# A change to a kernel

A Trainium2 kernel in raw Bass. Each change is traced through the code before it is run; then its result is given, and at the end why.

## The inputs

From the reference program:

~~~python
kernel_name = 'mk_decoder_postln_d1_seqx_r4_81af96'
~~~

The reference program's inputs, by name, type and shape:

~~~text
x: float32 [4, 512, 512]
ctx_2048: float32 [4, 512, 512]
L0_attn_W_K: float32 [16, 128, 512]
L0_attn_W_Q: float32 [16, 128, 512]
L0_attn_W_V: float32 [16, 128, 512]
L0_attn_W_O: float32 [512, 2048]
L0_xattn_gamma: float32 []
L0_ffn_W_g: float32 [2048, 512]
L0_ffn_W_u: float32 [2048, 512]
L0_ffn_W_d: float32 [512, 2048]
~~~

## The kernel

This version passes the check below. Parts that the changes do not touch are left out, as marked.

~~~python
import math
from contextlib import ExitStack
import numpy as np
import concourse.bass as bass
from concourse import mybir
F32 = mybir.dt.float32
F32R = mybir.dt.float32r
BF16 = mybir.dt.bfloat16
ALU = mybir.AluOpType
ACT = mybir.ActivationFunctionType
AX = mybir.AxisListType
P = 128
B, S, D = 4, 512, 512
H, DH = 16, 128
XH, XD = 8, 64
HID = 2048
NT = S // P
NC = D // P
NHT = HID // P
SPLIT = ((0, 0), (0, 1), (1, 0))
# ... lines 21 to 25 left out
class Norm:
    def __init__(self, ctx, nc, name):
        sb = lambda n, shape: ctx.enter_context(nc.sbuf_tensor(f"{name}_{n}", shape, F32))
# ... lines 29 to 32 left out
        sem = lambda n: ctx.enter_context(nc.semaphore(f"{name}_{n}"))
# ... lines 34 to 38 left out
def wait_apart(eng, k, sem, value):
    if not isinstance(value, int):
        if eng.engine not in k.wait_value:
            k.wait_value[eng.engine] = eng.alloc_register("wait_value")
        eng.reg_mov(k.wait_value[eng.engine], value)
        value = k.wait_value[eng.engine]
    eng.wait_ge(k.ready, 1)
    eng.wait_ge(sem, value)
def start_at_one(nc, k, *sems):
    for sem in sems:
        nc.vector.memset(k.unused[:, k.started:k.started + 1], 0.0).then_inc(sem, 1)
        k.started += 1
# ... lines 51 to 54 left out
        last = nc.vector.bn_stats(norm.stats[:, t, :], x)
# ... lines 56 to 58 left out
        last = nc.vector.bn_aggr(norm.mv[:, t, :], norm.stats[:, t, :])
# ... lines 60 to 65 left out
        last = nc.vector.tensor_scalar(outs[t], x, norm.mv[:, t, 0:1], norm.rstd[:, t:t + 1],
                                       ALU.subtract, ALU.mult)
# ... lines 68 to 71 left out
def attention(nc, x_in, wk, wq, wv, wo, wg, wu, wd, acc, wT_ffn, k, norm):
# ... lines 73 to 100 left out
    NPAIR = P * NT * (NT + 1) // 2
    S_BANK = [(0, 0), (0, P), (1, 0), (2, 0)]
    PT_GROUPS = [(0,), (1,), (2, 3)]
    with ExitStack() as ctx:
        sb = lambda n, shape, dt=F32: ctx.enter_context(nc.sbuf_tensor(n, shape, dt))
        sem = lambda n: ctx.enter_context(nc.semaphore(n))
        xT = [sb(f"xT_{p}", [P, NC, B * S], F32R) for p in ("hi", "lo")]
        raw = {n: sb(f"raw_{n}", [P, D]) for n in ("wk", "wq", "wv", "wo")}
        wT = {n: [sb(f"{n}T_{p}", [P, D], F32R) for p in ("hi", "lo")] for n in raw}
        kT = [sb(f"kT_{p}", [P, S], F32R) for p in ("hi", "lo")]
        qT = [sb(f"qT_{p}", [P, S], F32R) for p in ("hi", "lo")]
        vT = sb("vT", [P, S])
        v = [sb(f"v_{p}", [P, S], F32R) for p in ("hi", "lo")]
        probs = sb("probs", [P, NPAIR])
        raw_ffn = sb("raw_ffn", [P, 2, D])
        sign_ffn = sb("sign_ffn", [P, 2, D], BF16)
        pT = [sb(f"pT_{p}", [P, NPAIR], F32R) for p in ("hi", "lo")]
        zT = [sb(f"zT_{p}", [P, S], F32R) for p in ("hi", "lo")]
        low = sb("neg_max", [P, 2, NT])
        total = sb("prob_sum", [P, 2, NT])
        recip = sb("prob_recip", [P, 2, NT])
        banks = [ctx.enter_context(nc.psum_tensor(f"attn_bank{i}", [P, 512], F32)) for i in range(8)]
        proj_bank, score_bank, o_bank, z_bank = banks[0:2], banks[2:5], banks[5:7], banks[7]
# ... lines 124 to 131 left out
        scores_full, logits_ready, exp_done = sem("scores_full"), sem("logits_ready"), sem("exp_done")
        recip_ready = sem("recip_ready")
        pt_full, pt_hi, pt_lo = sem("pt_full"), sem("pt_hi"), sem("pt_lo")
        z_full, z_hi, z_lo = sem("z_full"), sem("z_hi"), sem("z_lo")
# ... lines 136 to 143 left out
        def wait_bank(pe, h, b, name, last):
            i = ORDER[last].index((b, name)) - 2
            if i >= 0:
                pb, pn = ORDER[last][i]
                if pn in WHOLE:
                    pe.wait_ge(proj_hi, full_count(h, pb, pn, last))
                else:
                    pe.wait_ge(proj_lo, lo_count(h, pb, pn, last))
            else:
                pe.wait_ge(proj_lo, h * LO_HEAD + (LO_START + i + 1))
        dest = {"k": kT, "q": qT, "v": v, **wT}
        with nc.Block() as block:
            @block.sync
            def _(sp):
# ... lines 158 to 176 left out
                def next_ffn(h, last):
                    sp.wait_ge(signed, h * 2 + 1)
                    load_d(h)
                    if not last:
                        sp.wait_ge(signed, h * 2 + 2)
                        load_gu(h + 1)
                load_gu(0)
                with sp.Fori(0, H - 2) as h:
                    next_ffn(h, False)
                    sp.wait_ge(proj_full, full_count(h, 2, "wv", False))
                    for n, w in (("wk", wk), ("wq", wq), ("wv", wv)):
                        sp.dma_start(raw[n][:], w[bass.ds(h + 2, 1), :, :].rearrange("o h d -> (o h) d")).then_inc(qkv_loaded, 16)
                    sp.wait_ge(proj_full, full_count(h, B - 1, "wo", False))
                    sp.dma_start(raw["wo"][:].rearrange("p (c f) -> p c f", f=DH),
                                 wo_v[:, :, bass.ds((h + 2) * DH, DH)]).then_inc(wo_loaded, 16)
# ... lines 192 to 198 left out
            def _(pe):
# ... lines 200 to 216 left out
                def scores():
                    for t in range(NT):
                        bank, col = S_BANK[t]
# ... lines 220 to 222 left out
                        if t > 0:
                            last.then_inc(scores_full, 1)
# ... lines 225 to 253 left out
                def step(h, b, last):
                    more = not (last and b == B - 1)
                    nb = (b + 1) % B
# ... lines 257 to 263 left out
                    pe.wait_ge(exp_done, i * NT + NT)
                    for g, js in enumerate(PT_GROUPS):
                        for j in js:
                            for t in range(j, NT):
                                at = pt_at[j] - pt_at[js[0]] + (t - j) * P
                                lt = nc.tensor.transpose(score_bank[g][:, at:at + P],
                                                         probs[:, s_at[t] + j * P:s_at[t] + (j + 1) * P], k.ident[:])
                        lt.then_inc(pt_full, 1)
# ... lines 272 to 279 left out
                    if b < 2:
# ... lines 281 to 283 left out
                        bank = bank_of(b, name, last)[:].bitcast(BF16)
                        for m in range((2, 1)[b]):
                            for c in range(NC):
                                at = (m * NC + c) * P
                                lt = nc.tensor.transpose(bank[:, at:at + P], sign_ffn[:, m, c * P:(c + 1) * P], k.ident16[:])
                        lt.then_inc(proj_full, 1)
# ... lines 290 to 295 left out
                    for j in range(NT):
                        if j < len(PT_GROUPS):
                            pe.wait_ge(pt_lo, i * len(PT_GROUPS) + (j + 1))
# ... lines 299 to 303 left out
                    last_mm.then_inc(z_full, 1)
# ... lines 305 to 328 left out
            def _(act):
                def hi(out, bank, cols, done):
                    nc.scalar.copy(out, bank[:, 0:cols]).then_inc(done, 1)
                def exps(i, par):
                    for t in range(NT):
                        cols = slice(s_at[t], s_at[t] + (t + 1) * P)
                        act.wait_ge(logits_ready, i * NT + (t + 1))
                        nc.scalar.activation(probs[:, cols], probs[:, cols], ACT.Exp, bias=low[:, par, t:t + 1], scale=-1.0,
                                             accum_out=total[:, par, t:t + 1]).then_inc(exp_done, 1)
# ... lines 338 to 349 left out
                def step(h, b, last):
                    more = not (last and b == B - 1)
                    i = h * B + b
                    if b < 2:
                        act.wait_ge(ffn_loaded, h * 48 + (32, 48)[b])
                        if b == 1:
                            act.wait_ge(proj_full, full_count(h, 0, "ffn_gu", last))
                        n = (2, 1)[b]
                        nc.scalar.activation(sign_ffn[:, 0:n, :], raw_ffn[:, 0:n, :], ACT.Sign).then_inc(signed, 1)
                    if more:
                        group(h, b, "k", last)
                        group(h, b, "q", last)
                    for g, js in enumerate(PT_GROUPS):
                        act.wait_ge(pt_full, i * len(PT_GROUPS) + (g + 1))
                        cols = sum(P * (NT - j) for j in js)
                        hi(pT[0][:, pt_at[js[0]]:pt_at[js[0]] + cols], score_bank[g], cols, pt_hi)
                    if more:
                        group(h, b, "vT", last)
                    if b == 2 and not last:
                        for name in ("wk", "wq", "wv"):
                            group(h, b, name, last)
                    if b == 0:
                        act.wait_ge(proj_full, full_count(h, b, "ffn_gu", last))
                        bank = bank_of(b, "ffn_gu", last)[:].bitcast(BF16).rearrange("p (m c f) -> p m c f", m=2, f=P)
                        nc.scalar.copy(gT[:, :, bass.ds(h * P, P)], bank[:, 0, :, :])
                        nc.scalar.copy(uT[:, :, bass.ds(h * P, P)], bank[:, 1, :, :]).then_inc(proj_hi, 1)
                    if b == 1:
                        act.wait_ge(proj_full, full_count(h, b, "ffn_d", last))
                        nc.scalar.copy(dT[:, bass.ds(h * D, D)], bank_of(b, "ffn_d", last)[:].bitcast(BF16)[:, 0:D]).then_inc(proj_hi, 1)
                    act.wait_ge(z_full, i + 1)
                    hi(zT[0][:], z_bank, S, z_hi)
                    if more:
                        exps(i + 1, (b + 1) % 2)
                        group(h, b, "v", last)
                    if b == B - 1 and not last:
                        group(h, b, "wo", last)
                with act.Fori(0, H - 1) as h:
                    for b in range(B):
                        step(h, b, False)
                for b in range(B):
                    step(H - 1, b, True)
            @block.vector
            def _(dve):
                def lo(parts, bank, at, cols, done):
                    nc.vector.tensor_tensor(parts[1][:, at:at + cols], bank[:, 0:cols], parts[0][:, at:at + cols].bitcast(F32),
                                            ALU.subtract).then_inc(done, 1)
                def rows_of_scores(i, par):
                    for t in range(NT):
                        bank, col = S_BANK[t]
                        wait_apart(dve, k, scores_full, i * 3 + (bank + 1))
                        n = (t + 1) * P
                        nc.vector.tensor_tensor_reduce(
                            out=probs[:, s_at[t]:s_at[t] + n], in0=score_bank[bank][:, col:col + n],
                            in1=k.mask[:, S - n:S], scale=-SCALE, scalar=3.0e38, op0=ALU.add, op1=ALU.min,
                            accum_out=low[:, par, t:t + 1]).then_inc(logits_ready, 1)
                start_at_one(nc, k, o_added)
                for t in range(B * NT):
                    dve.wait_ge(xt_hi, t + 1)
                    cols = slice(t * P, (t + 1) * P)
                    nc.vector.tensor_tensor(xT[1][:, :, cols], X_BANK[t % len(X_BANK)][:].rearrange("p (c n) -> p c n", n=P),
                                            xT[0][:, :, cols].bitcast(F32), ALU.subtract).then_inc(xt_lo, 1)
                for n, name in enumerate(START):
                    if name == "v":
                        rows_of_scores(0, 0)
                    if name != "vT":
                        dve.wait_ge(proj_hi, n + 1)
                        lo(dest[name], proj_bank[n % 2], 0, 512, proj_lo)
                def group(h, b, name, last):
                    dve.wait_ge(proj_hi, full_count(h, b, name, last))
                    lo(dest[name], bank_of(b, name, last), 0, 512, proj_lo)
                def step(h, b, last):
                    more = not (last and b == B - 1)
                    i = h * B + b
                    par = b % 2
                    if more:
                        group(h, b, "k", last)
                        group(h, b, "q", last)
                    dve.wait_ge(exp_done, i * NT + NT)
                    nc.vector.reciprocal(recip[:, par, :], total[:, par, :]).then_inc(recip_ready, 1)
                    for g, js in enumerate(PT_GROUPS):
                        dve.wait_ge(pt_hi, i * len(PT_GROUPS) + (g + 1))
                        lo(pT, score_bank[g], pt_at[js[0]], sum(P * (NT - j) for j in js), pt_lo)
                    if b == 2 and not last:
                        for name in ("wk", "wq", "wv"):
                            group(h, b, name, last)
                    dve.wait_ge(z_hi, i + 1)
                    lo(zT, z_bank, 0, S, z_lo)
                    if more:
                        rows_of_scores(i + 1, (b + 1) % 2)
                    dve.wait_ge(recip_ready, i + 1)
                    for t in range(NT):
                        dve.wait_ge(o_full, i * NT + (t + 1))
                        nc.vector.scalar_tensor_tensor(out=acc[:, b * NT + t, :], in0=O_BANK[t][:], scalar=recip[:, par, t:t + 1],
                                                       in1=acc[:, b * NT + t, :], op0=ALU.mult, op1=ALU.add).then_inc(o_added, 1)
                    if more:
                        group(h, b, "v", last)
                    if b == B - 1 and not last:
                        group(h, b, "wo", last)
                    if last:
                        dve.wait_ge(o_added, i * NT + (NT + 1))
                        tiles = [acc[:, b * NT + t, :] for t in range(NT)]
                        norm_stats(nc, dve, k, norm, tiles, LN_EPS, b, first=(b == 0))
                        norm_apply(nc, dve, norm, tiles, tiles, b)
                with dve.Fori(0, H - 1) as h:
                    for b in range(B):
                        step(h, b, False)
                for b in range(B):
# ... lines 457 to 482 stand in the diff
        x_hi, x_lo = sem("xn_hi"), sem("xn_lo")
        vt_full, vt_hi, vt_lo = sem("xvt_full"), sem("xvt_hi"), sem("xvt_lo")
        scores_full, max_ready, exp_done = sem("xscores_full"), sem("xmax_ready"), sem("xexp_done")
# ... lines 486 to 518 stand in the diff
                    nc.gpsimd.tensor_scalar(cp[par][0][:], twice[par][:], 1.0, 1.0, ALU.mult, ALU.mult).then_inc(cp_hi, 1)
# ... lines 520 to 707 stand in the diff
    with ExitStack() as ctx:
        sb = lambda n, shape, dt=F32: ctx.enter_context(nc.sbuf_tensor(n, shape, dt))
        sem = lambda n: ctx.enter_context(nc.semaphore(n))
        wdT = sb("wdT_f32r", [P, NHT * D], F32R)
        xhat = sb("xhat", [P, NT, D])
        scaled = sb("scaled", [P, NT, D])
        xq = sb("xq", [P, NT, D], BF16)
        xqT = sb("xqT", [P, NC, S], BF16)
        amax = sb("amax", [P, NT])
        steps = sb("levels_per_unit", [P, NT])
        step_next = sb("quant_step_next", [P, NT])
        step_now = sb("quant_step_now", [P, NT])
        spread = sb("spread_step", [P, NT, P])
        row_step = sb("row_step", [P, S])
        gate = [sb(f"gate{i}", [P, S]) for i in range(2)]
        silu = [sb(f"silu{i}", [P, S]) for i in range(2)]
        prod = [sb(f"prod{i}", [P, S]) for i in range(2)]
        pT = [[sb(f"prod{i}_{p}", [P, S], F32R) for p in ("hi", "lo")] for i in range(2)]
        g_bank = [ctx.enter_context(nc.psum_tensor(f"g_bank{i}", [P, 512], F32)) for i in range(2)]
        u_bank = [ctx.enter_context(nc.psum_tensor(f"u_bank{i}", [P, 512], F32)) for i in range(2)]
        y_bank = [ctx.enter_context(nc.psum_tensor(f"y_bank{i}", [P, 512], F32)) for i in range(4)]
        amax_ready, steps_a, steps_ready, scaled_ready, spread_ready = (
            sem("amax_ready"), sem("quant_recip"), sem("steps_ready"), sem("scaled_ready"), sem("spread_ready"))
        wd_ready = sem("wd_ready")
        xq_ready, step_kept = sem("xq_ready"), sem("step_kept")
        row_full, row_ready = sem("row_full"), sem("row_ready")
        xqt_full, xqt_ready = sem("xqt_full"), sem("xqt_ready")
        gu_full, gate_ready, silu_ready, prod_ready = sem("gu_full"), sem("gate_ready"), sem("silu_ready"), sem("prod_ready")
        p_hi, p_lo, down_done = sem("p_hi"), sem("p_lo"), sem("down_done")
        y_full, y_added, stored = sem("y_full"), sem("y_added"), sem("stored")
        N2_STATS, N2_APPLY, NQ_STATS, NQ_APPLY, STEPS, SCALED, QUANTISE, SPREAD = 3, 5, 6, 8, 9, 10, 11, 12
        N3_STATS, N3_APPLY = 0, 2
        X_BANKS = (g_bank[0], u_bank[0])
        def tiles_of(b):
            return [acc[:, bass.ds(b * NT + t, 1), :].rearrange("p o d -> p (o d)") for t in range(NT)]
        with nc.Block() as block:
            @block.sync
            def _(sp):
                with sp.Fori(0, B) as b:
                    sp.wait_ge(norm3.done, b + 1)
                    sp.dma_start(out_v[:, bass.ds(b * NT, NT), :], acc[:, bass.ds(b * NT, NT), :]).then_inc(stored, 16)
                sp.wait_ge(stored, 16 * B)
            @block.gpsimd
            def _(pool):
                def split_lo(b, t):
                    i = t % 2
                    pool.wait_ge(p_hi, b * NHT + (t + 1))
                    nc.gpsimd.tensor_tensor(pT[i][1][:], prod[i][:], pT[i][0][:].bitcast(F32), ALU.subtract).then_inc(p_lo, 1)
                norm_gpsimd(nc, pool, norm2, k.minus_half, 0)
                norm_gpsimd(nc, pool, norm_q, k.minus_half, 0)
                def batch(b, first, last):
                    for t in range(NHT):
                        if t == N3_STATS and not first:
                            norm_gpsimd(nc, pool, norm3, k.minus_half, b - 1)
                        split_lo(b, t)
                        if t == N2_STATS - 1 and not last:
                            norm_gpsimd(nc, pool, norm2, k.minus_half, b + 1)
                        if t == NQ_STATS - 1 and not last:
                            norm_gpsimd(nc, pool, norm_q, k.minus_half, b + 1)
                batch(0, True, False)
                with pool.Fori(1, B - 1) as b:
                    batch(b, False, False)
                batch(B - 1, False, True)
                norm_gpsimd(nc, pool, norm3, k.minus_half, B - 1)
            @block.tensor
            def _(pe):
                def turn_x(b, first):
# ... lines 775 to 777 left out
                    for c in range(NC):
                        bank = X_BANKS[c // 2][:].bitcast(BF16)
                        for t in range(NT):
                            at = c % 2 * S + t * P
                            last = nc.tensor.transpose(bank[:, at:at + P], xq[:, t, c * P:(c + 1) * P], k.ident16[:])
# ... lines 783 to 815 left out
                def batch(b, first, last):
                    pe.wait_ge(xqt_ready, b * 2 + 2)
                    pe.wait_ge(row_ready, b + 1)
                    gate_up(b, 0)
                    gate_up(b, 1)
                    for t in range(NHT):
                        if t + 2 < NHT:
                            gate_up(b, t + 2)
                        if t == NHT - 2 and not last:
                            turn_x(b + 1, False)
                        down(b, t, first)
                        if t == NHT - 2 and not last:
                            spread_steps(b + 1)
# ... lines 829 to 833 left out
            def _(act):
                def keep_xqT(b):
                    for c in range(2):
                        act.wait_ge(xqt_full, b * 2 + (c + 1))
                        nc.scalar.copy(xqT[:, 2 * c:2 * c + 2, :],
                                       X_BANKS[c][:].bitcast(BF16).rearrange("p (c n) -> p c n", n=S)).then_inc(xqt_ready, 1)
                def keep_steps(b):
                    act.wait_ge(row_full, b + 1)
                    nc.scalar.copy(row_step[:], g_bank[0][:]).then_inc(row_ready, 1)
                for t in range(NHT):
                    nc.scalar.copy(wdT[:, t * D:(t + 1) * D], dT[:, t * D:(t + 1) * D]).then_inc(wd_ready, 1)
                keep_xqT(0)
                keep_steps(0)
                def hi(b, t):
# ... lines 848 to 851 left out
                    nc.scalar.copy(pT[i][0][:], prod[i][:]).then_inc(p_hi, 1)
                def batch(b, last):
                    for t in range(NHT):
                        i = t % 2
                        act.wait_ge(gate_ready, b * NHT + (t + 1))
                        nc.scalar.activation(silu[i][:], gate[i][:], ACT.Silu).then_inc(silu_ready, 1)
                        if t >= 1:
                            hi(b, t - 1)
                    if not last:
                        keep_xqT(b + 1)
                    hi(b, NHT - 1)
                    if not last:
                        keep_steps(b + 1)
# ... lines 865 to 868 left out
            def _(dve):
# ... lines 870 to 880 left out
                def quant_steps(b, first):
# ... lines 882 to 884 left out
                    nc.vector.tensor_reduce(amax[:], xhat[:], AX.X, ALU.max, apply_absolute_value=True).then_inc(amax_ready, 1)
                    dve.wait_ge(amax_ready, b + 1)
                    nc.vector.tensor_scalar(step_next[:], amax[:], 1.0 / 127.0, None, ALU.mult)
                    nc.vector.reciprocal(steps[:], amax[:]).then_inc(steps_a, 1)
                    dve.wait_ge(steps_a, b + 1)
                    nc.vector.tensor_scalar(steps[:], steps[:], 127.0, None, ALU.mult).then_inc(steps_ready, 1)
# ... lines 891 to 924 left out
                def product(b, t):
# ... lines 926 to 929 left out
                    nc.vector.tensor_tensor(prod[i][:], u_bank[i][:], silu[i][:], ALU.mult).then_inc(prod_ready, 1)
                def batch(b, first, last):
# ... lines 932 to 936 left out
                    for t in range(NHT):
                        i = t % 2
                        dve.wait_ge(gu_full, b * NHT + (t + 1))
                        nc.vector.tensor_tensor(gate[i][:], g_bank[i][:], row_step[:], ALU.mult).then_inc(gate_ready, 1)
# ... lines 941 to 967 left out
                    for t in range(NT):
                        dve.wait_ge(y_full, b * NT + (t + 1))
                        nc.vector.scalar_tensor_tensor(out=tiles[t], in0=y_bank[t][:], scalar=step_now[:, t:t + 1],
                                                       in1=tiles[t], op0=ALU.mult, op1=ALU.add).then_inc(y_added, 1)
# ... lines 972 to 977 left out
class Constants:
    def __init__(self, ctx, nc):
        sb = lambda n, shape, dt=F32: ctx.enter_context(nc.sbuf_tensor(n, shape, dt))
        self.ident = sb("ident", [P, P])
# ... lines 982 to 1004 left out
def decoder_layer(nc, x, context, wk, wq, wv, wo, gamma, wg, wu, wd, out):
    with ExitStack() as ctx:
        acc = ctx.enter_context(nc.sbuf_tensor("acc", [P, B * NT, D], F32))
# ... lines 1008 to 1033 left out
~~~

## The check

Each version is built for the chip and then run in the instruction-level simulator with its race detector on. The run must end, and the outputs must be finite and agree with the reference within bounds. A version can fail by a data race, a semaphore race, a deadlock, NaN or inf, wrong values, a read of memory that it has not written, or a refusal by the build. The simulator fills memory that was never written with NaN and refuses most reads of bytes that still belong to an earlier tile. The race detector takes semaphore waits and drains, with what follows from them, as order. Queue order serves between TensorE's matmuls and transposes, except in the row-tile case below; on another engine it does not order a compute instruction's write after an earlier compute instruction's read, whatever the distance. It also counts as data races, when nothing orders them, two engines on one PSUM bank and 32-partition quadrant, reads included; two matmuls from different row tiles of one tiling mode into one bank and quadrant; and two Pool instructions in which different Q7 cores both read or both write the same 16 partitions, the cores being counted from each operand's start partition. A wait on an engine's compute instruction covers its earlier compute instructions. Most reads of SBUF or PSUM bytes last written under another tensor's name are refused, padding included.

## Change 1, to the kernel above

~~~diff
--- before.py
+++ after.py
@@ -457,26 +457,29 @@
                     step(H - 1, b, True)
                 dve.wait_ge(norm.done, B)
 def cross_attention(nc, ctx_in, gamma_in, acc, k):
+    S_AHEAD, PT_AHEAD = 10, NT - 2
     ctx_v = ctx_in.rearrange("b (t p) d -> p (b t) d", p=P)
     XSCALE = 1.0 / math.sqrt(XD)
+    ITEMS, UNITS = B * XH, B * XH * NT
+    PAIRS = XH // 2
     with ExitStack() as ctx:
         sb = lambda n, shape, dt=F32: ctx.enter_context(nc.sbuf_tensor(n, shape, dt))
         sem = lambda n: ctx.enter_context(nc.semaphore(n))
         gamma = sb("gamma", [P, 1])
-        nat = sb("ctx_rows", [P, NT, D])
+        nat = sb("ctx_rows", [P, PAIRS, D])
         twice = [sb(f"ctx_twice{i}", [P, D]) for i in range(2)]
-        val = [sb(f"val_{p}", [P, NT, NT, 4, XD], F32R) for p in ("hi", "lo")]
+        val = [sb(f"val_{p}", [P, NT, PAIRS, 4, XD], F32R) for p in ("hi", "lo")]
         xs = [sb(f"xs{i}", [P, D], F32R) for i in range(2)]
         cp = [[sb(f"cp{i}_{p}", [P, D], F32R) for p in ("hi", "lo")] for i in range(2)]
-        probs = [sb(f"xprobs{i}", [P, NT, S]) for i in range(2)]
+        probs = [sb(f"xprobs{i}", [P, NT, S]) for i in range(4)]
         pT = [sb(f"xpT_{p}", [P, NT, S], F32R) for p in ("hi", "lo")]
-        negmax = sb("xneg_max", [P, 2, NT])
-        total = sb("xprob_sum", [P, 2, NT])
-        recip = sb("xprob_recip", [P, 2, NT])
-        banks = [ctx.enter_context(nc.psum_tensor(f"x_bank{i}", [P, 512], F32)) for i in range(7)]
-        pt_bank, score_bank, z_bank = banks[0:4], banks[4:6], banks[6]
+        negmax = sb("xneg_max", [P, 4, NT])
+        total = sb("xprob_sum", [P, 4, NT])
+        recip = sb("xprob_recip", [P, 4, NT])
+        banks = [ctx.enter_context(nc.psum_tensor(f"x_bank{i}", [P, 512], F32)) for i in range(8)]
+        pt_bank, score_bank, z_bank = banks[0:4], banks[4:6], banks[6:8]
         gamma_loaded = sem("gamma_loaded")
-        nat_loaded = sem("ctx_loaded")
+        nat_loaded = [sem(f"ctx_loaded{p}") for p in range(PAIRS)]
         twice_loaded = [sem(f"ctx_twice_loaded{i}") for i in range(2)]
         zeroed = sem("x_zeroed")
         cp_hi, cp_ready = sem("cp_hi"), sem("cp_ready")
@@ -486,33 +489,67 @@
         recip_ready, probs_ready = sem("xrecip_ready"), sem("xprobs_ready")
         pt_full, pt_hi, pt_lo = sem("xpt_full"), sem("xpt_hi"), sem("xpt_lo")
         z_full, z_added = sem("xz_full"), sem("xz_added")
+        def ahead(b, h, d):
+            return b + (h + d) // XH, (h + d) % XH
+        def exists(n, limit):
+            return not isinstance(n, int) or 0 <= n < limit
+        def wait_count(eng, sem, value):
+            if not isinstance(value, int) or value > 0:
+                eng.wait_ge(sem, value)
+        def values_follow(b, h):
+            return h % 2 == 1 and exists(b + 1, B)
+        def s_slot(u):
+            return u + u // (2 * NT)
+        def v_slot(pair):
+            return s_slot(2 * NT * pair + 2 * NT - 1) + 1
+        assert s_slot(XH * NT) % 2 == 0
+        def batches(eng, step):
+            for h in range(XH):
+                step(-1, h)
+            with eng.Fori(0, B - 1) as b:
+                for h in range(XH):
+                    step(b, h)
+            for h in range(XH):
+                step(B - 1, h)
         with nc.Block() as block:
             @block.sync
             def _(sp):
-                sp.dma_start(gamma[:], gamma_in[None, :].to_broadcast([P, 1])).then_inc(gamma_loaded, 16)
                 def load_twice(b, h):
                     for half in range(2):
                         sp.dma_start(twice[h % 2][half * XD:(half + 1) * XD, :],
                                      ctx_in[bass.ds(b, 1), h * XD:(h + 1) * XD, :].rearrange("o r d -> (o r) d")).then_inc(twice_loaded[h % 2], 16)
+                def load_values(b, pair):
+                    sp.dma_start(nat[:, pair, :], ctx_v[:, bass.ds(b * NT + pair, 1), :].rearrange("p o d -> p (o d)")).then_inc(nat_loaded[pair], 16)
                 load_twice(0, 0)
-                sp.dma_start(nat[:], ctx_v[:, 0:NT, :]).then_inc(nat_loaded, 16)
+                for pair in range(2):
+                    load_values(0, pair)
                 load_twice(0, 1)
-                def batch(b, last):
+                for pair in range(2, PAIRS):
+                    load_values(0, pair)
+                sp.dma_start(gamma[:], gamma_in[None, :].to_broadcast([P, 1])).then_inc(gamma_loaded, 16)
+                for pair in range(PAIRS):
+                    sp.wait_ge(vt_full, pair + 1)
+                    load_values(1, pair)
+                def step(b, h):
+                    m = b * XH + h
+                    nb, nh = ahead(b, h, 6)
+                    if exists(m + 6, ITEMS) and exists(m + 4, ITEMS):
+                        wait_count(sp, cp_ready, m + 5)
+                        load_twice(nb, nh)
+                    if h % 2 == 1 and not isinstance(b, int):
+                        sp.wait_ge(vt_full, (b + 1) * PAIRS + (h // 2 + 1))
+                        load_values(b + 2, h // 2)
+                for h in range(XH):
+                    step(-1, h)
+                with sp.Fori(0, B - 2) as b:
                     for h in range(XH):
-                        if not (last and h + 2 >= XH):
-                            sp.wait_ge(cp_ready, b * XH + (h + 1))
-                            load_twice(b if h + 2 < XH else b + 1, (h + 2) % XH)
-                        if h == 0 and not last:
-                            sp.wait_ge(vt_full, b * NT + NT)
-                            sp.dma_start(nat[:], ctx_v[:, bass.ds((b + 1) * NT, NT), :]).then_inc(nat_loaded, 16)
-                with sp.Fori(0, B - 1) as b:
-                    batch(b, False)
-                batch(B - 1, True)
+                        step(b, h)
+                for h in range(XH):
+                    step(B - 2, h)
+                for h in range(XH):
+                    step(B - 1, h)
             @block.gpsimd
             def _(pool):
-                for p in range(2):
-                    last = nc.gpsimd.memset(val[p][:].bitcast(F32), 0.0)
-                last.then_inc(zeroed, 1)
                 def split_context(b, h):
                     par = h % 2
                     wait_apart(pool, k, twice_loaded[par], b * (16 * XH) + 32 * (h // 2 + 1))
@@ -520,188 +557,175 @@
                     pool.wait_ge(cp_hi, b * XH + (h + 1))
                     nc.gpsimd.tensor_tensor(cp[par][1][:], twice[par][:], cp[par][0][:].bitcast(F32),
                                             ALU.subtract).then_inc(cp_ready, 1)
-                def normalise(m, par):
-                    wait_apart(pool, k, recip_ready, m + 1)
-                    for t in range(NT):
-                        nc.gpsimd.tensor_scalar(probs[par][:, t, :], probs[par][:, t, :], recip[:, par, t:t + 1], 1.0,
-                                                ALU.mult, ALU.mult).then_inc(probs_ready, 1)
-                split_context(0, 0)
-                split_context(0, 1)
-                normalise(0, 0)
-                pool.wait_ge(scores_full, NT)
-                split_context(0, 2)
-                def step(b, h, last):
+                def step(b, h):
                     m = b * XH + h
-                    if not (last and h == XH - 1):
-                        normalise(m + 1, (h + 1) % 2)
-                    if not (last and h + 3 >= XH):
-                        wait_apart(pool, k, scores_full, m * NT + 2 * NT)
-                        split_context(b if h + 3 < XH else b + 1, (h + 3) % XH)
-                with pool.Fori(0, B - 1) as b:
-                    for h in range(XH):
-                        step(b, h, False)
-                for h in range(XH):
-                    step(B - 1, h, True)
+                    if exists(m + 4, ITEMS):
+                        if exists(m + 2, ITEMS):
+                            wait_apart(pool, k, scores_full, m * NT + 3 * NT)
+                        split_context(*ahead(b, h, 4))
+                    if exists(m + 2, ITEMS):
+                        wait_apart(pool, k, recip_ready, m + 3)
+                        q = (h + 2) % 4
+                        for t in range(NT):
+                            nc.gpsimd.tensor_scalar(probs[q][:, t, :], probs[q][:, t, :], recip[:, q, t:t + 1], 1.0,
+                                                    ALU.mult, ALU.mult).then_inc(probs_ready, 1)
+                batches(pool, step)
             @block.tensor
             def _(pe):
-                def transpose_values(b):
-                    pe.wait_ge(nat_loaded, b * 16 + 16)
+                def transpose_values(b, h, u):
+                    pair = h // 2
+                    bank = score_bank[v_slot(pair) % 2]
+                    pe.wait_ge(nat_loaded[pair], b * 16 + 32)
+                    wait_count(pe, exp_done, u + S_AHEAD)
                     for j in range(NT):
-                        for t in range(NT):
-                            last = nc.tensor.transpose(pt_bank[j][:, t * P:(t + 1) * P], nat[:, t, j * P:(j + 1) * P], k.ident[:])
-                        last.then_inc(vt_full, 1)
-                def scores_tile(m, h, t):
+                        last = nc.tensor.transpose(bank[:, j * P:(j + 1) * P], nat[:, pair, j * P:(j + 1) * P], k.ident[:])
+                    last.then_inc(vt_full, 1)
+                def scores_tile(b, h, j, v):
+                    u = h * NT + j
+                    wait_bank(b, u, v)
+                    nb, nh = ahead(b, h, (j + S_AHEAD) // NT)
+                    t = (j + S_AHEAD) % NT
+                    if t == 0:
+                        pe.wait_ge(cp_ready, nb * XH + (nh + 1))
+                        pe.wait_ge(x_lo, nb * XH + (nh + 1))
                     for p in range(2):
-                        last = nc.tensor.matmul(score_bank[t % 2][:], xs[h % 2][:, t * P:(t + 1) * P], cp[h % 2][p][:],
+                        last = nc.tensor.matmul(score_bank[s_slot(u) % 2][:], xs[nh % 2][:, t * P:(t + 1) * P], cp[nh % 2][p][:],
                                                 start=(p == 0), stop=(p == 1))
                     last.then_inc(scores_full, 1)
-                pe.wait_ge(zeroed, 1)
-                transpose_values(0)
-                for h in range(2):
-                    pe.wait_ge(x_lo, h + 1)
-                    pe.wait_ge(cp_ready, h + 1)
-                    for t in range(NT):
-                        if h * NT + t >= 2:
-                            pe.wait_ge(exp_done, h * NT + t - 1)
-                        scores_tile(h, h, t)
-                def step(b, h, last):
+                def wait_bank(b, u, v):
+                    if isinstance(v, int) and v < 2:
+                        pe.wait_ge(vt_lo, v + 1)
+                    elif u % (2 * NT) == 0:
+                        pe.wait_ge(exp_done, v)
+                    elif u % (2 * NT) == 1:
+                        if isinstance(b, int) and b == B - 1 and u > 1:
+                            pe.wait_ge(exp_done, v - 2)
+                        else:
+                            pe.wait_ge(vt_lo, (b + 1) * PAIRS + u // (2 * NT))
+                    else:
+                        pe.wait_ge(exp_done, v - 1)
+                def step(b, h):
                     m = b * XH + h
                     par, pair = h % 2, h // 2
-                    if h == 0:
-                        pe.wait_ge(vt_lo, b * NT + NT)
-                    pe.wait_ge(probs_ready, m * NT + NT)
                     for j in range(NT):
-                        for t in range(NT):
-                            lt = nc.tensor.transpose(pt_bank[j][:, t * P:(t + 1) * P], probs[par][:, t, j * P:(j + 1) * P], k.ident[:])
-                        lt.then_inc(pt_full, 1)
-                    more = not (last and h + 2 >= XH)
-                    if more:
-                        pe.wait_ge(cp_ready, m + 3)
-                        pe.wait_ge(x_lo, m + 3)
-                    for j in range(NT):
-                        if more:
-                            pe.wait_ge(exp_done, m * NT + (NT + j + 3))
-                            scores_tile(m + 2, h + 2, j)
-                        if j == 0 and par == 0:
-                            pe.wait_ge(z_added, b * (XH // 2) + (pair + 1))
-                        pe.wait_ge(pt_lo, m * NT + (j + 1))
-                        for n, (vp, pp) in enumerate(SPLIT):
-                            lt = nc.tensor.matmul(z_bank[:], val[vp][:, j, pair, 2 * par:2 * par + 2, :].rearrange("p a d -> p (a d)"),
-                                                  pT[pp][:, j, :], start=(par == 0 and j == 0 and n == 0),
-                                                  stop=(par == 1 and j == NT - 1 and n == 2))
-                    if par == 1:
-                        lt.then_inc(z_full, 1)
-                    if h == XH - 1 and not last:
-                        transpose_values(b + 1)
+                        u = m * NT + j
+                        if exists(u + PT_AHEAD, UNITS):
+                            nh = ahead(b, h, (j + PT_AHEAD) // NT)[1]
+                            jt = (j + PT_AHEAD) % NT
+                            if jt == 0:
+                                pe.wait_ge(probs_ready, u + PT_AHEAD + NT)
+                            for t in range(NT):
+                                lt = nc.tensor.transpose(pt_bank[jt][:, t * P:(t + 1) * P],
+                                                         probs[nh % 4][:, t, jt * P:(jt + 1) * P], k.ident[:])
+                            lt.then_inc(pt_full, 1)
+                        if exists(u + S_AHEAD, UNITS):
+                            scores_tile(b, h, j, u + S_AHEAD)
+                        if exists(u, UNITS):
+                            if j == 0 and par == 0:
+                                pe.wait_ge(z_added, b * PAIRS + (pair + 1))
+                                pe.wait_ge(vt_lo, b * PAIRS + (pair + 1))
+                            pe.wait_ge(pt_lo, u + 1)
+                            for n, (vp, pp) in enumerate(SPLIT):
+                                lt = nc.tensor.matmul(z_bank[pair % 2][:], val[vp][:, j, pair, 2 * par:2 * par + 2, :].rearrange("p a d -> p (a d)"),
+                                                      pT[pp][:, j, :], start=(par == 0 and j == 0 and n == 0),
+                                                      stop=(par == 1 and j == NT - 1 and n == 2))
+                            if par == 1 and j == NT - 1:
+                                lt.then_inc(z_full, 1)
+                        if j == NT - 1 and values_follow(b, h):
+                            transpose_values(b, h, u)
+                for h in range(XH):
+                    step(-1, h)
+                pe.wait_ge(zeroed, 1)
                 with pe.Fori(0, B - 1) as b:
                     for h in range(XH):
-                        step(b, h, False)
+                        step(b, h)
                 for h in range(XH):
-                    step(B - 1, h, True)
-            def quarters(x, j):
-                return x[:, j, :, 0:4:3, :]
+                    step(B - 1, h)
+            def values_of(x, pair):
+                return x[:, :, pair, 0:4:3, :]
+            def transposed(pair):
+                return score_bank[v_slot(pair) % 2][:].rearrange("p (a c d) -> p a c d", a=NT, c=2)
             @block.scalar
             def _(act):
-                def values_hi(b):
+                def step(b, h):
+                    m = b * XH + h
                     for j in range(NT):
-                        act.wait_ge(vt_full, b * NT + (j + 1))
-                        nc.scalar.copy(quarters(val[0], j), pt_bank[j][:].rearrange("p (a c d) -> p a c d", a=NT, c=2)).then_inc(vt_hi, 1)
-                def x_split_hi(b, h):
-                    rows = slice(h % 2 * XD, (h % 2 + 1) * XD)
-                    nc.scalar.activation(xs[h % 2][rows, :], acc[rows, bass.ds(b * NT + h // 2, 1), :].rearrange("p o d -> p (o d)"),
-                                         ACT.Copy, scale=XSCALE).then_inc(x_hi, 1)
-                def exp_tile(m, par, t):
-                    act.wait_ge(max_ready, m * NT + (t + 1))
-                    nc.scalar.activation(probs[par][:, t, :], score_bank[t % 2][:], ACT.Exp, bias=negmax[:, par, t:t + 1],
-                                         accum_out=total[:, par, t:t + 1]).then_inc(exp_done, 1)
-                x_split_hi(0, 0)
-                x_split_hi(0, 1)
-                act.wait_ge(zeroed, 1)
-                values_hi(0)
-                for h in range(2):
-                    for t in range(NT):
-                        exp_tile(h, h, t)
-                    if h == 0:
-                        x_split_hi(0, 2)
-                def step(b, h, last):
-                    m = b * XH + h
-                    par = h % 2
-                    more = not (last and h + 2 >= XH)
-                    for j in range(NT):
-                        act.wait_ge(pt_full, m * NT + (j + 1))
-                        nc.scalar.copy(pT[0][:, j, :], pt_bank[j][:]).then_inc(pt_hi, 1)
-                        if j >= 1 and more:
-                            exp_tile(m + 2, par, j - 1)
-                    if more:
-                        exp_tile(m + 2, par, NT - 1)
-                    if not (last and h + 3 >= XH):
-                        act.wait_ge(scores_full, m * NT + 2 * NT)
-                        x_split_hi(b if h + 3 < XH else b + 1, (h + 3) % XH)
-                    if h == XH - 1 and not last:
-                        values_hi(b + 1)
-                with act.Fori(0, B - 1) as b:
-                    for h in range(XH):
-                        step(b, h, False)
-                for h in range(XH):
-                    step(B - 1, h, True)
+                        u = m * NT + j
+                        if exists(u + S_AHEAD - 1, UNITS):
+                            v = u + S_AHEAD - 1
+                            q = (h + (j + S_AHEAD - 1) // NT) % 4
+                            t = (j + S_AHEAD - 1) % NT
+                            slot = s_slot((h * NT + j - 1) % (XH * NT))
+                            act.wait_ge(max_ready, v + 1)
+                            nc.scalar.activation(probs[q][:, t, :], score_bank[slot % 2][:], ACT.Exp, bias=negmax[:, q, t:t + 1],
+                                                 accum_out=total[:, q, t:t + 1]).then_inc(exp_done, 1)
+                        if exists(u + PT_AHEAD, UNITS):
+                            jt = (j + PT_AHEAD) % NT
+                            act.wait_ge(pt_full, u + PT_AHEAD + 1)
+                            nc.scalar.copy(pT[0][:, jt, :], pt_bank[jt][:]).then_inc(pt_hi, 1)
+                        if j == 2 and exists(m + 4, ITEMS):
+                            nb, nh = ahead(b, h, 4)
+                            rows = slice(nh % 2 * XD, (nh % 2 + 1) * XD)
+                            if exists(m + 2, ITEMS):
+                                act.wait_ge(scores_full, m * NT + 3 * NT)
+                            nc.scalar.activation(xs[nh % 2][rows, :], acc[rows, bass.ds(nb * NT + nh // 2, 1), :].rearrange("p o d -> p (o d)"),
+                                                 ACT.Copy, scale=XSCALE).then_inc(x_hi, 1)
+                    if values_follow(b, h):
+                        pair = h // 2
+                        act.wait_ge(vt_full, (b + 1) * PAIRS + (pair + 1))
+                        nc.scalar.copy(values_of(val[0], pair), transposed(pair)).then_inc(vt_hi, 1)
+                batches(act, step)
             @block.vector
             def _(dve):
-                def values_lo(b):
-                    for j in range(NT):
-                        dve.wait_ge(vt_hi, b * NT + (j + 1))
-                        nc.vector.tensor_tensor(quarters(val[1], j), pt_bank[j][:].rearrange("p (a c d) -> p a c d", a=NT, c=2),
-                                                quarters(val[0], j).bitcast(F32), ALU.subtract).then_inc(vt_lo, 1)
-                def x_split_lo(b, h):
-                    rows = slice(h % 2 * XD, (h % 2 + 1) * XD)
-                    other = slice((1 - h % 2) * XD, (2 - h % 2) * XD)
-                    dve.wait_ge(x_hi, b * XH + (h + 1))
-                    nc.vector.scalar_tensor_tensor(out=xs[h % 2][other, :], in0=acc[rows, bass.ds(b * NT + h // 2, 1), :].rearrange("p o d -> p (o d)"),
-                                                   scalar=XSCALE, in1=xs[h % 2][rows, :].bitcast(F32),
-                                                   op0=ALU.mult, op1=ALU.subtract).then_inc(x_lo, 1)
-                def max_tile(m, par, t):
-                    dve.wait_ge(scores_full, m * NT + (t + 1))
-                    nc.vector.tensor_reduce(negmax[:, par, t:t + 1], score_bank[t % 2][:], AX.X, ALU.max, negate=True).then_inc(max_ready, 1)
-                def reciprocals(m, par):
-                    dve.wait_ge(exp_done, m * NT + NT)
-                    nc.vector.reciprocal(recip[:, par, :], total[:, par, :]).then_inc(recip_ready, 1)
-                start_at_one(nc, k, z_added)
-                dve.wait_ge(gamma_loaded, 16)
-                x_split_lo(0, 0)
-                x_split_lo(0, 1)
-                dve.wait_ge(zeroed, 1)
-                values_lo(0)
-                for t in range(NT):
-                    max_tile(0, 0, t)
-                reciprocals(0, 0)
-                for t in range(NT):
-                    max_tile(1, 1, t)
-                x_split_lo(0, 2)
-                def step(b, h, last):
+                for p in range(2):
+                    last = nc.vector.memset(val[p][:, :, :, 1:3, :].bitcast(F32), 0.0)
+                last.then_inc(zeroed, 1)
+                start_at_one(nc, k, z_added, z_added)
+                def step(b, h):
                     m = b * XH + h
                     par, pair = h % 2, h // 2
-                    more = not (last and h + 2 >= XH)
-                    if not (last and h == XH - 1):
-                        reciprocals(m + 1, 1 - par)
                     for j in range(NT):
-                        dve.wait_ge(pt_hi, m * NT + (j + 1))
-                        nc.vector.tensor_tensor(pT[1][:, j, :], pt_bank[j][:], pT[0][:, j, :].bitcast(F32), ALU.subtract).then_inc(pt_lo, 1)
-                        if more:
-                            max_tile(m + 2, par, j)
-                    if not (last and h + 3 >= XH):
-                        x_split_lo(b if h + 3 < XH else b + 1, (h + 3) % XH)
-                    if par == 1:
-                        dve.wait_ge(z_full, b * (XH // 2) + (pair + 1))
+                        u = m * NT + j
+                        if j == NT - 1 and exists(m + 2, ITEMS):
+                            q = (h + 2) % 4
+                            dve.wait_ge(exp_done, m * NT + 3 * NT)
+                            nc.vector.reciprocal(recip[:, q, :], total[:, q, :]).then_inc(recip_ready, 1)
+                        if exists(u + S_AHEAD, UNITS):
+                            q = (h + (j + S_AHEAD) // NT) % 4
+                            t = (j + S_AHEAD) % NT
+                            dve.wait_ge(scores_full, u + S_AHEAD + 1)
+                            nc.vector.tensor_reduce(negmax[:, q, t:t + 1], score_bank[s_slot(h * NT + j) % 2][:], AX.X, ALU.max,
+                                                    negate=True).then_inc(max_ready, 1)
+                        if exists(u + PT_AHEAD, UNITS):
+                            jt = (j + PT_AHEAD) % NT
+                            dve.wait_ge(pt_hi, u + PT_AHEAD + 1)
+                            nc.vector.tensor_tensor(pT[1][:, jt, :], pt_bank[jt][:], pT[0][:, jt, :].bitcast(F32), ALU.subtract).then_inc(pt_lo, 1)
+                        if j == 2 and exists(m + 4, ITEMS):
+                            nb, nh = ahead(b, h, 4)
+                            rows = slice(nh % 2 * XD, (nh % 2 + 1) * XD)
+                            other = slice((1 - nh % 2) * XD, (2 - nh % 2) * XD)
+                            dve.wait_ge(x_hi, nb * XH + (nh + 1))
+                            nc.vector.scalar_tensor_tensor(out=xs[nh % 2][other, :], in0=acc[rows, bass.ds(nb * NT + nh // 2, 1), :].rearrange("p o d -> p (o d)"),
+                                                           scalar=XSCALE, in1=xs[nh % 2][rows, :].bitcast(F32),
+                                                           op0=ALU.mult, op1=ALU.subtract).then_inc(x_lo, 1)
+                    if par == 1 and exists(m, ITEMS):
+                        dve.wait_ge(z_full, b * PAIRS + (pair + 1))
                         tile = acc[:, bass.ds(b * NT + pair, 1), :].rearrange("p o d -> p (o d)")
-                        nc.vector.scalar_tensor_tensor(out=tile, in0=z_bank[:], scalar=gamma[:, 0:1], in1=tile,
+                        nc.vector.scalar_tensor_tensor(out=tile, in0=z_bank[pair % 2][:], scalar=gamma[:, 0:1], in1=tile,
                                                        op0=ALU.mult, op1=ALU.add).then_inc(z_added, 1)
-                    if h == XH - 1 and not last:
-                        values_lo(b + 1)
+                    if values_follow(b, h):
+                        dve.wait_ge(vt_hi, (b + 1) * PAIRS + (pair + 1))
+                        nc.vector.tensor_tensor(values_of(val[1], pair), transposed(pair), values_of(val[0], pair).bitcast(F32),
+                                                ALU.subtract).then_inc(vt_lo, 1)
+                for h in range(XH):
+                    step(-1, h)
+                dve.wait_ge(gamma_loaded, 16)
                 with dve.Fori(0, B - 1) as b:
                     for h in range(XH):
-                        step(b, h, False)
+                        step(b, h)
                 for h in range(XH):
-                    step(B - 1, h, True)
-                dve.wait_ge(z_added, B * XH // 2 + 1)
+                    step(B - 1, h)
+                dve.wait_ge(z_added, B * PAIRS + 2)
 def ffn(nc, acc, wT, out, k, norm2, norm_q, norm3):
     out_v = out.rearrange("b (t p) d -> p (b t) d", p=P)
     gT, uT, dT = wT
~~~

### Trace

1. Hunks in order.
 - Setup: S_AHEAD=10 and PT_AHEAD=2. `nat` becomes one slot per pair, `probs` 4 buffers, `negmax`/`total`/`recip` 4 rows, `z_bank` 2 banks (8 banks in all), `nat_loaded` one semaphore per pair.
 - Helpers: `ahead`, `exists`, `wait_count`, `values_follow`, `s_slot`, `v_slot`, `batches` (which adds a lead-in batch -1).
 - sync: loads issued per pair, then a loop on `vt_full`, then steps that load `twice`.
 - gpsimd: split runs 4 items ahead, normalise 2 ahead; the memset leaves.
 - tensor: value transposes go to `score_bank`; scores run 10 units ahead, probability transposes 2 ahead.
 - scalar and vector: the same offsets, except that scalar's exp runs S_AHEAD - 1 = 9 units ahead; DVE zeroes the middle quarters of `val` and starts `z_added` at 2.

2. Numbers: B=4, XH=8, NT=4, PAIRS=4, ITEMS=32, UNITS=128. On PE, step (b,h), tile j has u=(8b+h)*4+j and scores unit v=u+10. In batch -1, u runs from -32 to -1, so v=0 comes at u=-10 (h=5, j=2) and v=9 at u=-1. Value transposes come after j=3 of h=1,3,5,7, at u=-25, -17, -9 and -1.

3. Do the two score banks alternate safely with values between them? s_slot inserts one slot per 8 units.
 - Pair 0 takes slot 8 (bank 0) and pair 1 slot 17 (bank 1).
 - v=0 has local u 22, slot 24, bank 0, and waits `vt_lo` 1. v=1 is slot 25, bank 1, and waits `vt_lo` 2.
 - Pair 2 is slot 26, bank 0, and waits `exp_done` -9+10=1, which covers v=0.
 - v=2 is slot 27, bank 1, and waits `exp_done` 2. v=3 is slot 28, bank 0, and waits `vt_lo` 3.
 - Pair 3 is slot 35, bank 1, and waits `exp_done` 9, covering v=8 (slot 33).
 - Batch 0: v=10, slot 0, waits `exp_done` 10; v=11, slot 1, waits `vt_lo` 4.
 - Batch 3 has no values: local 9, slot 10, bank 0 was last used at local 6 (v-3), and `exp_done` v-2 covers it.
 The banks hold.

4. Are the 4-deep rings safe? The exp of item n overwrites `probs[n%4]`, last read by PE for item n-4. Unit v waits `max_ready`, hence `scores_full`, and PE issued v at u=v-10 after transposes through v-8, past item n-4. `pT` slot jt is rewritten after `pt_full`, which follows the z matmul of unit w-4 on PE. These close with `act.wait_ge(pt_full, u + PT_AHEAD + 1)`.

5. Z banks: pair p waits `z_added` p+1. With two starting increments that means pair p-2 has been added. `start_at_one(nc, k, z_added, z_added)` uses one more column of `k.unused`, whose width is in left-out lines; no verdict rests on it. The memset of quarters 1:3 is disjoint from quarters 0 and 3, which ACT and DVE write, and PE waits `zeroed` before the first z matmul.

6. Space: cross-attention per partition is nat 8, twice 4, val 32, xs 4, cp 8, probs 32, pT 16 KiB, about 104 KiB. The attention phase lists at least 64 KiB for `xT` alone and about 127 KiB in all beside the same outer tensors, so this phase is the smaller. PSUM is 8 banks, as in attention.

7. The sync queue executes its waits in order. Before any step it issues `load_twice(0, 0)`, `load_values` for pairs 0 and 1, `load_twice(0, 1)`, pairs 2 and 3, and gamma. Then comes
`for pair in range(PAIRS): sp.wait_ge(vt_full, pair + 1); load_values(1, pair)`.
Only afterwards does `for h in range(XH): step(-1, h)` run. Its first load is at h=4: m=-4, item m+6=2. So at the loop only items 0 and 1 of `twice` are on chip. Can `vt_full` reach 4 on those two items?

8. `vt_full` is incremented only by `transpose_values`, once per pair.
 - Pairs 0 and 1 (u=-25, -17) need only `nat_loaded` 16, since `wait_count` gets -15 and -7 and emits nothing. vt_full=2.
 - Pair 2 (u=-9) needs `exp_done` 1, thus v=0, item 0: `cp_ready` 1 and `x_lo` 1. Item 0 is loaded; vt_full=3.
 - Pair 3 sits after j=3 of step(-1,7), so PE must first pass j=2 of that step: u=-2, v=8.

9. At u=-2, `nb, nh = ahead(-1, 7, (2 + 10)//4)` gives -1+10//8=0 and nh=2, with t=12%4=0. Therefore PE runs `pe.wait_ge(cp_ready, nb * XH + (nh + 1))`, a wait for 3. The third `cp_ready` comes from Pool's `split_context(0, 2)` in step(-1,6).

10. That split starts with `wait_apart(pool, k, twice_loaded[par], b * (16 * XH) + 32 * (h // 2 + 1))`: par 0, value 32*2=64. Item 0's two DMAs gave 32. The other 32 come from `load_twice(0, 2)`, which stands in the sync queue's step(-1,4), behind the loop's last wait, `vt_full` 4.

11. Does anything else open the circle? There is no other `load_twice` call on any engine and no other increment of `vt_full`. PE's queue runs v=8 before pair 3, and an unmet wait holds what follows in that queue. The cycle: sync waits for `vt_full` 4; PE, before its fourth increment, waits for `cp_ready` 3; Pool, before that, waits for `twice_loaded[0]` 64; sync issues that load only after its own wait. No timing alters it. The removed code loaded all of `nat` at once, and its reload wait followed the h=0 load of item 2, so it had no such order.

12. Does everything up to that point proceed? Items 0 and 1 split with `cp_ready` 1 and 2. v=0..7 run, with `exp_done` advancing through ACT's u=v-9 slots. Item 0 is normalised only after the blocked split in Pool's step(-1,6), so PE in fact stops slightly earlier, at u=-2's `pe.wait_ge(probs_ready, u + PT_AHEAD + NT)`, a wait for 4. This corrects step 9's exact stopping line and keeps the same cycle, since Pool's normalise stands behind the same `twice_loaded[0]` 64 wait.

13. Weighing: banks, rings and zeroing close on printed waits; the `k.unused` width is unseen. The cycle sync, PE, Pool, sync is certain on every schedule and falls in the lead-in of cross-attention, before any output. The forecast is a deadlock.

Verdict before the run: it deadlocks (chance of passing: 3 in 100).

### Result

The version deadlocked.

~~~text
DeadlockException: Deadlock detected!
simulate(): machine quiescent with 28 timeline(s) still parked — deadlock:
  core 0 I-2289: parked on SemWait { wait: SyncWait { sync_type: semaphore, id: 160, ant_name: Some("xvt_full"), wait_mode: sem_ge_imm, wait_value: Some(4), wait_reg: None }, receive_overhead_ns: 0 }
  core 0 I-2477: parked on SemWait { wait: SyncWait { sync_type: semaphore, id: 153, ant_name: Some("ctx_twice_loaded0"), wait_mode: sem_ge_imm, wait_value: Some(64), wait_reg: None }, receive_overhead_ns: 35 }
  core 0 I-2823: parked on SemWait { wait: SyncWait { sync_type: semaphore, id: 167, ant_name: Some("xprobs_ready"), wait_mode: sem_ge_imm, wait_value: Some(4), wait_reg: None }, receive_overhead_ns: 29 }
  core 0 I-3839: parked on SemWait { wait: SyncWait { sync_type: semaphore, id: 168, ant_name: Some("xpt_full"), wait_mode: sem_ge_imm, wait_value: Some(1), wait_reg: None }, receive_overhead_ns: 8 }
[cut]
~~~

## Trying a fix

Steps 7 to 12 found this circle: `xvt_full` 4 is sync's reload loop, `ctx_twice_loaded0` 64 is Pool's split of item 2, and `xprobs_ready` 4 is PE's stop; `xpt_full` 1 follows. Sync must interleave the batch 1 reloads with the `twice` loads. The message is cut.

~~~diff
--- before.py
+++ after.py
@@ -528,7 +528,4 @@
                     load_values(0, pair)
                 sp.dma_start(gamma[:], gamma_in[None, :].to_broadcast([P, 1])).then_inc(gamma_loaded, 16)
-                for pair in range(PAIRS):
-                    sp.wait_ge(vt_full, pair + 1)
-                    load_values(1, pair)
                 def step(b, h):
                     m = b * XH + h
@@ -537,5 +534,5 @@
                         wait_count(sp, cp_ready, m + 5)
                         load_twice(nb, nh)
-                    if h % 2 == 1 and not isinstance(b, int):
+                    if h % 2 == 1 and exists(b + 2, B):
                         sp.wait_ge(vt_full, (b + 1) * PAIRS + (h // 2 + 1))
                         load_values(b + 2, h // 2)
~~~

In batch -1 the step now waits for `vt_full` 1 to 4 at h=1, 3, 5, 7. Items 2 and 3 are loaded before the waits for 3 and 4, so PE can reach both. Batches 2 and 3 of values still load in the loop, and B - 2 and B - 1 load none. Every `nat` slot still waits for its own transpose. The remaining risk is a race or a wrong bank later, which the deadlock hid; the printed waits appear to close. Chance of passing: 88 in 100.

The patched version passed the check.

The run confirms that the patched order ends and passes the check; the patched version was not run on a chip. The patch cures the fault and keeps the reloads per pair. It gives up a little freedom: the batch 1 reload of pair 2 now stands behind the waits for `cp_ready` 1 and 2, and that of pair 3 behind those up to 4. By the same counts, moving the removed loop behind the `step(-1, h)` calls would also serve (not run), so the interleaving that the try says sync "must" have is one cure and not the only one.

## Why change 1 failed

The rule comes from the code: each queue stops at an unmet wait, so a load on which that wait depends must not stand behind it in the same queue. Before the change, the load of item 2 stood ahead of the `nat` reload wait in the same batch. A chip would be harmed too (not run): the Trainium skill's page on debugging hangs names unsatisfiable semaphore waits as a cause of hangs.

The trace in hindsight. The forecast was right, and by the real cause. Steps 7 to 10 decided it, and their counts of 4 and 64 hold.

Step 9's "a wait for 3" on `cp_ready` is not where PE parks. At u=-2 the `probs_ready` wait for 4 comes first, as step 12 already corrects and I-2823 confirms. The `cp_ready` 3 wait that step 11 names does lie later in the same trip, so the circle stands.

Steps 5 and 13 left the width of `k.unused` open, on left-out lines. The patched version keeps `start_at_one(nc, k, z_added, z_added)` and passes, which settles it for the check. The trace named no second fault, and the run showed none.

To carry over. When loads or waits on one in-order queue are moved or regrouped, list what each wait there needs from the other engines, and check that no load feeding that chain stands behind the wait in that queue.
